# A change to a kernel

A Trainium2 kernel in raw Bass. Each change is traced through the code before it is run; then its result is given, and at the end why.

## The inputs

The reference program's inputs, by name, type and shape:

~~~text
x: float32 [64, 128, 256]
adj: int32 [64, 128, 128]
L0_gnn_attn_w: float32 [3, 512]
L0_gnn_attn_b: float32 [3]
L0_gnn_W1: float32 [3, 256, 1024]
L0_gnn_b1: float32 [3, 1024]
L0_gnn_W2: float32 [3, 1024, 256]
L0_gnn_b2: float32 [3, 256]
L0_gnn_g1: float32 [3, 256]
L0_gnn_beta1: float32 [3, 256]
L0_gnn_g2: float32 [3, 256]
L0_gnn_beta2: float32 [3, 256]
L1_gnn_W: float32 [256, 256]
L1_gnn_a: float32 [512, 1]
L2_gnn_weights: float32 [2, 256, 256]
L2_gnn_bias: float32 [16, 256]
L3_gnn_W: float32 [256, 256]
L3_gnn_b: float32 [256]
L3_gnn_attn: float32 [256, 256]
~~~

## The kernel

This version passes the check below. Parts that the changes do not touch are left out, as marked.

~~~python
import concourse.bass as bass
from concourse import mybir
from contextlib import ExitStack
F32, F16, BF16, I32 = mybir.dt.float32, mybir.dt.float16, mybir.dt.bfloat16, mybir.dt.int32
ALU, ACT, AX = mybir.AluOpType, mybir.ActivationFunctionType, mybir.AxisListType
B, N, D = 64, 128, 256
G = 4
NG = B // G
T = G * N
L = 3
KD = D // 128
H = 4 * D
KH = H // 128
STEPS = L * NG
EPS = 1e-5
SLOPE = 0.2
FAR = 9e15
WS = 64.0
HB = 3
PT_AT = 2
NG_FIRST = 4
PIECES = 4 * (L - 1)
AGG_AT = 6
def first_network(nc, xs, ident, half, bank, x, adj, attn_w, attn_b, w1, b1_down, w2, b2, g1, beta1, g2, beta2, g1_down, beta1_down):
    ctx = ExitStack()
    with ctx:
        def sb(name, shape, dt=F32):
            return ctx.enter_context(nc.sbuf_tensor(name, shape, dt))
        def sem(name):
            return ctx.enter_context(nc.semaphore(name))
# ... lines 31 to 41 left out
        b1c = sb("b1c", [128, L, KH])
        g1c = sb("g1c", [128, L, KD])
# ... lines 44 to 77 left out
        ff = bank[3:5]
        agg = bank[5:7]
        sp = bank[7]
        def pair(banks, g):
            return banks[g // 2][:, (g % 2) * D:(g % 2 + 1) * D]
        cols_in = sem("cols_in")
        cut_in = sem("cut_in")
# ... lines 85 to 98 left out
        w_used = sem("w_used")
        shift_ready = sem("shift_ready")
        b1_ready = sem("b1_ready")
        g1c_ready = sem("g1c_ready")
        w_split = sem("w_split")
        const_ready = sem("const_ready")
# ... lines 105 to 136 left out
        def piece_place(p):
            return p // 2 % (L - 1) + 1, p >= 2 * (L - 1), p % 2
        def piece_of(p):
            l, second, half_ = piece_place(p)
            if not second:
                return w1[l, 128 * half_:128 * (half_ + 1), :]
            return w2[l, 512 * half_:512 * (half_ + 1), :].rearrange("(k p) d -> p k d", p=128)
        def halves_of(p):
            l, second, half_ = piece_place(p)
            if not second:
                return w1h[:, l, half_, :], w1l[:, l, half_, :], g1c[:, l, half_:half_ + 1]
            return tuple(w[:, l, half_ * (KH // 2):(half_ + 1) * (KH // 2), :].rearrange("p k d -> p (k d)")
                         for w in (w2h, w2l)) + (WS,)
        @block.sync
        def _(eng):
            def load_x(g, b):
                eng.dma_start(xs[:, g, :, :], x[g].rearrange("g n d -> n g d")).then_inc(x_in[b], 16)
            def load_adj(b):
                for i in range(2):
                    eng.dma_start(adji[b][:, i, :, :], adj[2 * b + i].rearrange("g i j -> i g j"))\
                       .then_inc(adj_in[b], 16)
            def load_late_adj(g):
                eng.dma_start(late_adj[:, :, :], adj[g].rearrange("g i j -> i g j")).then_inc(late_adj_in, 16)
            load_x(0, 0)
            load_adj(0)
            eng.dma_start(stage[:, 0:2048].rearrange("p (k h) -> p k h", k=KD),
                          w1[0].rearrange("(k p) h -> p k h", p=128)).then_inc(w_in[0], 16)
            eng.dma_start(stage[:, 2048:4096].rearrange("p (k d) -> p k d", k=KH),
                          w2[0].rearrange("(k p) d -> p k d", p=128)).then_inc(w_in[1], 16)
            load_x(1, 1)
# ... lines 167 to 177 left out
            for g in range(NG_FIRST + 1, NG):
# ... lines 179 to 181 left out
                if piece < PIECES:
                    eng.wait_ge(late_low, piece - 1)
                    if piece == 2:
                        eng.wait_ge(shift_ready, 2)
                    eng.dma_start(late[:, piece % 2, :] if piece < 2 * KD else
                                  late[:, piece % 2, :].rearrange("p (k d) -> p k d", d=D),
                                  piece_of(piece)).then_inc(late_in[piece % 2], 16)
# ... lines 189 to 192 left out
        def _(eng):
# ... lines 194 to 199 left out
            eng.memset(one[:, :], 1.0).then_inc(one_ready, 1)
            eng.tensor_scalar(off_diag[:, :], ident[:, :], 1.0, FAR, ALU.subtract, ALU.mult).then_inc(init_chain, 1)
            for tile, src in ((g1b, g1), (betab, beta1), (junk_b2, b2), (g2b, g2), (beta2b, beta2)):
                eng.dma_start(tile[:, :, :] if tile is not junk_b2 else tile, src.partition_broadcast(128))\
                   .then_inc(gain_in, 16)
            eng.wait_ge(gain_in, 16 * 5)
            eng.tensor_tensor(out=betab[:, :, :], in0=betab[:, :, :], in1=junk_b2, op=ALU.add)\
               .then_inc(hb_chain, 1)
            def wide(t, l):
                return t[:, l, :].unsqueeze(1).to_broadcast([128, G, D])
            def root(var_ready, rstd_ready, ve, rstd, s):
                eng.wait_ge(var_ready, s + 1)
                eng.tensor_tensor(out=rstd[:, :], in0=ve[:, :], in1=half[:, :], op=ALU.pow).then_inc(rstd_ready, 1)
            def gain1(s, l):
                eng.wait_ge(z_ready, s + 1)
                eng.tensor_tensor(out=hb[:, s & 1, :, :], in0=z[:, :, :], in1=wide(g1b, l), op=ALU.mult)\
                   .then_inc(hb_chain, 1)
                eng.wait_ge(hb_chain, s + 2)
                eng.tensor_tensor(out=hb[:, s & 1, :, :], in0=hb[:, s & 1, :, :], in1=wide(betab, l), op=ALU.add)\
                   .then_inc(hb_ready, 1)
            def gain2(s, slot, l):
                eng.wait_ge(z2_ready, s + 1)
                eng.tensor_tensor(out=xs[:, slot, :, :], in0=z2[:, :, :], in1=wide(g2b, l), op=ALU.mult)\
                   .then_inc(x_chain, 1)
                eng.wait_ge(x_chain, s + 1)
                eng.tensor_tensor(out=xs[:, slot, :, :], in0=xs[:, slot, :, :], in1=wide(beta2b, l), op=ALU.add)\
                   .then_inc(x_stored, 1)
            def late_low_half(p):
                high, low, _ = halves_of(p)
                eng.wait_ge(late_high, p + 1)
                eng.tensor_tensor(out=low, in0=late[:, p % 2, :], in1=high, op=ALU.subtract).then_inc(late_low, 1)
            def late_mask(n):
                eng.wait_ge(late_edge_ready, 2 * n + 2)
                eng.tensor_tensor(out=mask[:, n + NG_FIRST, :, :], in0=late_edge[:, :, :],
                                  in1=off_diag[:, :].unsqueeze(1).to_broadcast([128, G, N]), op=ALU.mult)\
                   .then_inc(late_mask_done, 1)
            root(var1_ready, rstd1_ready, ve1, rstd1, 0)
            eng.wait_ge(shift_ready, L)
            eng.wait_ge(init_chain, 2)
            gain1(0, 0)
            def step(t, first=False, last=False, masks=False, piece=None):
                if not first:
                    u = t - 1
                    root(var2_ready, rstd2_ready, ve2, rstd2, u)
                    gain2(u, u & (NG - 1), layer(u))
                if masks:
                    late_mask(t - 1)
                if piece is not None:
                    late_low_half(piece)
                if not last:
                    s = t + 1
                    root(var1_ready, rstd1_ready, ve1, rstd1, s)
                    gain1(s, layer(s))
# ... lines 253 to 263 left out
        def _(eng):
            eng.dma_start(aw[:, :, :], attn_w.partition_broadcast(128)).then_inc(cols_in, 16)
            eng.dma_start(ab[:, :], attn_b.partition_broadcast(128)).then_inc(cols_in, 16)
            for tile, src in ((g1c, g1_down), (beta1c, beta1_down), (b1c, b1_down)):
                eng.dma_start(tile[:, :, :], src).then_inc(cut_in, 16)
            eng.wait_ge(g1c_ready, 1)
            eng.wait_ge(w_in[0], 16)
            for k in range(KD):
                eng.activation(w1h[:, 0, k, :], stage[:, H * k:H * (k + 1)], ACT.Copy,
                               scale=g1c[:, 0, k:k + 1]).then_inc(w_used, 1)
            eng.wait_ge(w_in[1], 16)
            eng.activation(w2h[:, 0, :, :].rearrange("p k h -> p (k h)"), stage[:, KD * H:2 * KD * H],
                           ACT.Copy, scale=WS).then_inc(w_used, 1)
            def late_high_half(p):
                high, _, scale = halves_of(p)
                eng.wait_ge(late_in[p % 2], 16 * (p // 2 + 1))
                if p < KD:
                    eng.wait_ge(shift_ready, 2)
                eng.activation(late[:, p % 2, :], late[:, p % 2, :], ACT.Copy, scale=scale).then_inc(late_scaled, 1)
                eng.wait_ge(late_scaled, p + 1)
                eng.activation(high, late[:, p % 2, :], ACT.Copy).then_inc(late_high, 1)
            def late_edges(n):
                eng.wait_ge(late_adj_in, 16 * (n + 1))
                wait(eng, late_mask_done, n)
                eng.activation(late_edge[:, :, :], late_adj[:, :, :], ACT.Relu).then_inc(late_edge_ready, 1)
                eng.wait_ge(late_edge_ready, 2 * n + 1)
                eng.activation(late_edge[:, :, :], late_edge[:, :, :], ACT.Relu, scale=-1.0, bias=one[:, 0:1])\
                   .then_inc(late_edge_ready, 1)
            def exps(s):
                eng.wait_ge(scores_ready, s + 1)
                for g in range(G):
                    ins = eng.activation(v[:, g, :], v[:, g, :], ACT.Exp, bias=nm[:, g:g + 1],
                                         accum_out=rs[:, g:g + 1])
                ins.then_inc(exp_done, 1)
            def heads(s):
                for k in range(KD):
                    eng.wait_ge(ht_ready, KD * s + k + 1)
                    eng.activation(ht[:, 0, k, :], agg[k][:, :], ACT.Copy).then_inc(hth_done, 1)
            def pt_copy(s):
                eng.wait_ge(pt_ready, s + 1)
                eng.activation(pts[:, :, :].rearrange("p g n -> p (g n)"), sp[:, :], ACT.Copy).then_inc(pt_copied, 1)
            def gelus(t, l, first=False, more=1):
                if not first:
                    eng.wait_ge(ff_ready, G * t)
                for m in range(KH):
                    eng.wait_ge(hid_ready, KH * t + m + 1)
                    if not (first and m < HB):
                        eng.wait_ge(gl_done, KH * t + reuse(m))
                    eng.activation(g32[:, m % HB, :], hid[m % HB][:, :], ACT.Gelu, scale=1.0 / WS,
                                   bias=b1c[:, l, m:m + 1]).then_inc(gelu_done, 1)
                    eng.wait_ge(gelu_done, KH * t + m + 1)
                    eng.activation(gt[:, 0, m, :], g32[:, m % HB, :], ACT.Copy).then_inc(gh_done, 1)
                    if m == PT_AT and more:
                        pt_copy(t + 1)
            exps(0)
            pt_copy(0)
            heads(0)
            exps(1)
            eng.wait_ge(b1_ready, L)
            gelus(0, 0, first=True)
            heads(1)
            exps(2)
            eng.wait_ge(one_ready, 1)
            late_edges(0)
            late_high_half(0)
            for t in range(1, PIECES):
                gelus(t, layer(t))
                late_edges(t)
                late_high_half(t)
                heads(t + 1)
                exps(t + 2)
            with eng.Fori(PIECES, NG - NG_FIRST) as t:
                gelus(t, layer(t))
                late_edges(t)
                heads(t + 1)
                exps(t + 2)
            with eng.Fori(NG - NG_FIRST, STEPS - 2) as t:
                gelus(t, layer(t))
                heads(t + 1)
                exps(t + 2)
            gelus(STEPS - 2, L - 1)
            heads(STEPS - 1)
            gelus(STEPS - 1, L - 1, more=0)
        @block.tensor
        def _(eng):
            def spread(s):
                eng.wait_ge(cols_done, 2 * G * (s + 1))
                for g in range(G):
                    ins = eng.transpose(sp[:, g * N:(g + 1) * N], sij[:, G + g:G + g + 1].to_broadcast([128, 128]),
                                        ident[:, :])
                ins.then_inc(spread_ready, 1)
            def turn(s):
                eng.wait_ge(exp_done, s + 1)
                for g in range(G):
                    ins = eng.transpose(sp[:, g * N:(g + 1) * N], v[:, g, :], ident[:, :])
                ins.then_inc(pt_ready, 1)
            def gather(s, slot, first=False):
                eng.wait_ge(pt_copied, s + 1)
                eng.wait_ge(x_ready, s + 1)
                if not first:
                    eng.wait_ge(htl_done, KD * s)
                for g in range(G):
                    eng.matmul(pair(agg, g), pts[:, g, :], xs[:, slot, g, :], start=True, stop=True)\
                       .then_inc(agg_ready, 1)
            def shift(l):
                tile = (stage, late[:, :, :].rearrange("p k h -> p (k h)"), last_w1)[l]
                for ready in ((w_in[0],), late_in, (last_in,))[l]:
                    eng.wait_ge(ready, 16)
                for m in range(KH):
                    for k in range(KD):
                        ins = eng.matmul(ff[0][:, KH * l + m:KH * l + m + 1], tile[:, H * k + 128 * m:H * k + 128 * (m + 1)],
                                         beta1c[:, l, k:k + 1], start=(k == 0), stop=(k == KD - 1))
                ins.then_inc(shift_ready, 1)
            def heads(s):
                eng.wait_ge(z_ready, s + 1)
                for k in range(KD):
                    for g in range(G):
                        ins = eng.transpose(agg[k][:, g * N:(g + 1) * N], z[:, g, k * 128:(k + 1) * 128], ident[:, :])
                    ins.then_inc(ht_ready, 1)
            def up(t, l, first, more):
                for m in range(KH):
                    if m == 0:
                        eng.wait_ge(htl_done, KD * (t + 1))
                    if not (first and m < HB):
                        eng.wait_ge(gelu_done, KH * t + reuse(m))
                    n = 0
                    for k in range(KD):
                        for w, a in ((w1h, 0), (w1h, 1), (w1l, 0)):
                            ins = eng.matmul(hid[m % HB][:, :], w[:, l, k, m * 128:(m + 1) * 128], ht[:, a, k, :],
                                             start=(n == 0), stop=(n == 3 * KD - 1))
                            n += 1
                    ins.then_inc(hid_ready, 1)
                    if m == PT_AT and more >= 1:
                        turn(t + 1)
                    if m == AGG_AT and more >= 1:
                        gather(t + 1, (t + 1) & (NG - 1))
            def down(t, l, g, first=False):
                if g == 0:
                    eng.wait_ge(b1_ready, L) if first else eng.wait_ge(z2_ready, t)
                for k in range(KH):
                    eng.wait_ge(gh_done, KH * t + k + 1) if g == 0 else None
                    eng.wait_ge(gl_done, KH * t + k + 1) if g == 0 else None
                    for a, w in ((0, w2h), (0, w2l), (1, w2h)):
                        ins = eng.matmul(pair(ff, g), gt[:, a, k, g * N:(g + 1) * N], w[:, l, k, :],
                                         start=(k == 0 and a == 0 and w is w2h), stop=(k == KH - 1 and a == 1))
                ins.then_inc(ff_ready, 1)
            eng.wait_ge(const_ready, 2)
            eng.wait_ge(cut_in, 16 * 3)
            shift(0)
            spread(0)
            shift(1)
            turn(0)
            gather(0, 0, first=True)
            shift(2)
            heads(0)
            spread(1)
            def step(t, l, first=False, more=2):
                up(t, l, first, more)
                for g in range(G):
                    down(t, l, g, first)
                    if g == 1 and more >= 2:
                        spread(t + 2)
                    if g == G - 2 and more >= 1:
                        heads(t + 1)
            eng.wait_ge(w_used, KD + 1)
            eng.wait_ge(w_split, KD + 1)
            step(0, 0, first=True)
            with eng.Fori(1, STEPS - 2) as t:
                step(t, layer(t))
            step(STEPS - 2, L - 1, more=1)
            step(STEPS - 1, L - 1, more=0)
        @block.vector
        def _(eng):
            def low_halves():
                for k in range(KD):
                    eng.wait_ge(w_used, k + 1)
                    eng.scalar_tensor_tensor(out=w1l[:, 0, k, :], in0=stage[:, H * k:H * (k + 1)],
                                             scalar=g1c[:, 0, k:k + 1], in1=w1h[:, 0, k, :],
                                             op0=ALU.mult, op1=ALU.subtract).then_inc(w_split, 1)
                eng.wait_ge(w_used, KD + 1)
                eng.scalar_tensor_tensor(out=w2l[:, 0, :, :].rearrange("p k h -> p (k h)"),
                                         in0=stage[:, KD * H:2 * KD * H], scalar=WS,
                                         in1=w2h[:, 0, :, :].rearrange("p k h -> p (k h)"),
                                         op0=ALU.mult, op1=ALU.subtract).then_inc(w_split, 1)
            def first_mask(g):
                eng.wait_ge(adj_in[g // 2], 32)
                if g:
                    eng.wait_ge(mask_chain, 2 * g)
                eng.scalar_tensor_tensor(out=edge, in0=adji[g // 2][:, g % 2, :, :], scalar=0.0,
                                         in1=ident[:, :].unsqueeze(1).to_broadcast([128, G, N]),
                                         op0=ALU.is_gt, op1=ALU.max).then_inc(mask_chain, 1)
                eng.wait_ge(mask_chain, 2 * g + 1)
                eng.tensor_scalar(mask[:, g, :, :], edge, 1.0, FAR, ALU.subtract, ALU.mult).then_inc(mask_chain, 1)
            def shift(l):
                eng.wait_ge(shift_ready, l + 1)
                eng.tensor_tensor(out=b1c[:, l, :], in0=b1c[:, l, :], in1=ff[0][:, KH * l:KH * (l + 1)], op=ALU.add)\
                   .then_inc(b1_ready, 1)
            eng.wait_ge(cut_in, 16 * 3)
            eng.tensor_scalar(g1c[:, :, :], g1c[:, :, :], WS, None, ALU.mult).then_inc(g1c_ready, 1)
            eng.wait_ge(const_ready, 2)
            eng.wait_ge(cols_in, 32)
            def cols(s, slot, l, graphs=range(G), first=False):
                eng.wait_ge(x_ready, s + 1)
                for g in graphs:
                    for a in range(2):
                        if not first or g:
                            eng.wait_ge(cols_done, 2 * G * s + 2 * g + a - 1)
                        ins = eng.scalar_tensor_tensor(out=junk[:, a, :], in0=xs[:, slot, g, :], scalar=1.0,
                                                       in1=aw[:, l, a * D:(a + 1) * D], op0=ALU.mult, op1=ALU.mult,
                                                       accum_out=sij[:, a * G + g:a * G + g + 1])
                        ins.then_inc(cols_done, 1)
            def scores(s, l):
                eng.wait_ge(cols_done, 2 * G * (s + 1))
                eng.wait_ge(spread_ready, s + 1)
                eng.scalar_tensor_tensor(out=v[:, :, :], in0=sp[:, :].rearrange("p (g n) -> p g n", g=G),
                                         scalar=ab[:, l:l + 1] if isinstance(l, int) else ab[:, bass.ds(l, 1)],
                                         in1=sij[:, 0:G].unsqueeze(2).to_broadcast([128, G, N]),
                                         op0=ALU.add, op1=ALU.add).then_inc(score_chain, 1)
            def scores_end(s, slot):
                eng.wait_ge(score_chain, 3 * s + 1)
                eng.scalar_tensor_tensor(out=v[:, :, :], in0=v[:, :, :], scalar=SLOPE, in1=v[:, :, :],
                                         op0=ALU.mult, op1=ALU.max).then_inc(score_chain, 1)
                eng.wait_ge(score_chain, 3 * s + 2)
                eng.tensor_tensor(out=v[:, :, :], in0=v[:, :, :], in1=mask[:, slot, :, :], op=ALU.add)\
                   .then_inc(score_chain, 1)
                eng.wait_ge(score_chain, 3 * s + 3)
                eng.tensor_reduce(nm[:, :], v[:, :, :], AX.X, ALU.max, negate=True).then_inc(scores_ready, 1)
            def recip(s):
                eng.wait_ge(exp_done, s + 1)
                eng.reciprocal(rinv[:, :], rs[:, :]).then_inc(rinv_ready, 1)
            def moments(zt, st, mv, ve, chain, base, var_ready):
                for g in range(G):
                    eng.wait_ge(chain, base + G + g)
                    eng.bn_stats(st[:, g, :], zt[:, g, :]).then_inc(chain, 1)
                    if g:
                        ins = eng.bn_aggr(mv[:, g - 1, :], st[:, g - 1, :])
                ins.then_inc(chain, 1)
                eng.wait_ge(chain, base + 2 * G + 1)
                eng.tensor_scalar(ve[:, 0:G - 1], mv[:, 0:G - 1, 1], EPS, None, ALU.add)
                eng.bn_aggr(mv[:, G - 1, :], st[:, G - 1, :]).then_inc(chain, 1)
                eng.wait_ge(chain, base + 2 * G + 2)
                eng.tensor_scalar(ve[:, G - 1:G], mv[:, G - 1:G, 1], EPS, None, ALU.add).then_inc(var_ready, 1)
            def gathered(s, slot, graphs=range(G), first=False):
                if not first and 0 in graphs:
                    eng.wait_ge(hb_ready, s)
                    eng.wait_ge(ht_ready, KD * s)
                eng.wait_ge(rinv_ready, s + 1)
                for g in graphs:
                    eng.wait_ge(agg_ready, G * s + g // 2 * 2 + 2)
                    eng.scalar_tensor_tensor(out=z[:, g, :], in0=pair(agg, g), scalar=rinv[:, g:g + 1],
                                             in1=xs[:, slot, g, :], op0=ALU.mult, op1=ALU.add).then_inc(ln1_chain, 1)
            def norm1(s):
                moments(z, st1, mv1, ve1, ln1_chain, (2 * G + 2) * s, var1_ready)
            def norm1_end(s):
                eng.wait_ge(rstd1_ready, s + 1)
                for g in range(G):
                    ins = eng.tensor_scalar(z[:, g, :], z[:, g, :], mv1[:, g, 0:1], rstd1[:, g:g + 1],
                                            ALU.subtract, ALU.mult)
                ins.then_inc(z_ready, 1)
            def head_low(s):
                for k in range(KD):
                    eng.wait_ge(hth_done, KD * s + k + 1)
                    eng.tensor_tensor(out=ht[:, 1, k, :], in0=agg[k][:, :], in1=ht[:, 0, k, :], op=ALU.subtract)\
                       .then_inc(htl_done, 1)
            def gelu_low(t, m):
                eng.wait_ge(gh_done, KH * t + m + 1)
                eng.tensor_tensor(out=gt[:, 1, m, :], in0=g32[:, m % HB, :], in1=gt[:, 0, m, :], op=ALU.subtract)\
                   .then_inc(gl_done, 1)
            def residual2(t, i, first=False):
                if i == 0:
                    eng.wait_ge(hb_ready, t + 1)
                    if not first:
                        eng.wait_ge(x_stored, t)
                eng.wait_ge(ff_ready, G * t + 2 * i + 2)
                eng.scalar_tensor_tensor(out=z2[:, 2 * i:2 * i + 2, :].rearrange("p g d -> p (g d)"),
                                         in0=ff[i][:, :], scalar=1.0 / WS,
                                         in1=hb[:, t & 1, 2 * i:2 * i + 2, :].rearrange("p g d -> p (g d)"),
                                         op0=ALU.mult, op1=ALU.add).then_inc(ln2_chain, 2)
            def norm2(t):
                moments(z2, st2, mv2, ve2, ln2_chain, (2 * G + 2) * t, var2_ready)
            def norm2_end(t):
                eng.wait_ge(rstd2_ready, t + 1)
                for g in range(G):
                    ins = eng.tensor_scalar(z2[:, g, :], z2[:, g, :], mv2[:, g, 0:1], rstd2[:, g:g + 1],
                                            ALU.subtract, ALU.mult)
                ins.then_inc(z2_ready, 1)
            cols(0, 0, 0, first=True)
            first_mask(0)
            scores(0, 0)
            eng.wait_ge(mask_chain, 2)
            scores_end(0, 0)
            for g in range(1, NG_FIRST):
                first_mask(g)
            low_halves()
            eng.wait_ge(mask_chain, 2 * NG_FIRST)
            recip(0)
            gathered(0, 0, first=True)
            norm1(0)
            norm1_end(0)
            head_low(0)
            cols(1, 1, 0)
            scores(1, 0)
            scores_end(1, 1)
            for l in range(L):
                shift(l)
            def step(t, first=False, more=2):
                if not first:
                    residual2(t - 1, 1)
                    norm2(t - 1)
                gelu_low(t, 0)
                gelu_low(t, 1)
                if not first:
                    norm2_end(t - 1)
                for m in range(2, KH):
                    if m == KH - 1 and more >= 1:
                        gathered(t + 1, (t + 1) & (NG - 1), (0,))
                    gelu_low(t, m)
                    if m >= KH - 1 - G and m < KH - 1 and more >= 2:
                        cols(t + 2, (t + 2) & (NG - 1), layer(t + 2), [m - (KH - 1 - G)])
                    if m == KH - 3 and more >= 1:
                        recip(t + 1)
                if more >= 1:
                    gathered(t + 1, (t + 1) & (NG - 1), range(1, G))
                    norm1(t + 1)
                if more >= 2:
                    scores(t + 2, layer(t + 2))
                if more >= 1:
                    norm1_end(t + 1)
                if more >= 2:
                    scores_end(t + 2, (t + 2) & (NG - 1))
                if more >= 1:
                    head_low(t + 1)
                residual2(t, 0, first)
# ... lines 597 to 604 left out
def wait(eng, sem, value):
    if not isinstance(value, int) or value > 0:
        eng.wait_ge(sem, value)
def other_networks(nc, xs, ident, half, bank, x, adj, w1g, a1g, w2g, bias, w3, b3_down, attn3, out):
    ctx = ExitStack()
    with ctx:
        def sb(name, shape, dt=F32):
            return ctx.enter_context(nc.sbuf_tensor(name, shape, dt))
        sems = {}
        def sem(name):
            sems[name] = ctx.enter_context(nc.semaphore(name))
            return sems[name]
# ... lines 617 to 668 left out
        class Norm:
            def __init__(self, name):
# ... lines 671 to 674 left out
                self.drop = sb(name + "_drop", [128, G])
                self.shift = sb(name + "_shift", [128, G])
                self.chain = sem(name + "_chain")
                self.var_ready = sem(name + "_var_ready")
                self.rstd_ready = sem(name + "_rstd_ready")
                self.done = sem(name + "_done")
                self.drop_ready = sem(name + "_drop_ready")
                self.shift_ready = sem(name + "_shift_ready")
        n1, n2, n3, n4 = Norm("n1"), Norm("n2"), Norm("n3"), Norm("n4")
        fp, fs = bank[0:2], bank[2]
        mp = bank[3:5]
        bp, bs = bank[5:7], bank[7]
        def pair(banks, g):
            return banks[g // 2][:, (g % 2) * D:(g % 2 + 1) * D]
        def flat(t):
            return t[:, :, :].rearrange("p a b -> p (a b)")
        def half_of(t, i):
            return t[:, 2 * i:2 * i + 2, :].rearrange("p g d -> p (g d)")
# ... lines 693 to 738 left out
        def steps(eng, step):
            for i in range(-3, 3):
                step(i, i % 2)
            with eng.Fori(0, (NG - 6) // 2) as h:
                step(2 * h + 3, 1)
                step(2 * h + 4, 0)
            for i in range(NG - 3, NG + 1):
                step(i, i % 2)
        def there(s):
            return not isinstance(s, int) or 0 <= s < NG
# ... lines 749 to 762 left out
            def load(s, b):
                eng.dma_start(adji[:, b, :, :], adj[s].rearrange("g i j -> i g j")).then_inc(adj_in[b], 16)
                eng.dma_start(xin[:, b, :, :], x[s].rearrange("g n d -> n g d")).then_inc(x_in[b], 16)
            def store(s):
                eng.wait_ge(n4.done, s + 1)
                eng.dma_start(out[s].rearrange("g n d -> n g d"), y[:, :, :]).then_inc(out_done, 16)
# ... lines 769 to 784 left out
        def _(eng):
# ... lines 786 to 789 left out
            eng.affine_select(out=pick[:, :, :], in_=pick[:, :, :], compare_op=ALU.not_equal, fill=1.0,
                              base=0, pattern=[[1, 4], [-1, 32]], channel_multiplier=0).then_inc(const_ready, 1)
            def root(n, s, shift=False):
                if there(s):
                    eng.wait_ge(n.var_ready, s + 1)
                    eng.tensor_tensor(out=n.rstd[:, :], in0=n.ve[:, :], in1=half[:, :], op=ALU.pow)\
                       .then_inc(n.rstd_ready, 1)
                    if shift:
                        eng.tensor_scalar(n.drop[:, :], n.mv[:, :, 0], -1.0, None, ALU.mult)\
                           .then_inc(n.drop_ready, 1)
                        eng.wait_ge(n.rstd_ready, s + 1)
                        eng.wait_ge(n.drop_ready, s + 1)
                        eng.tensor_tensor(out=n.shift[:, :], in0=n.drop[:, :], in1=n.rstd[:, :], op=ALU.mult)\
                           .then_inc(n.shift_ready, 1)
            def enter(s, b):
                if there(s):
                    eng.wait_ge(adj_in[b], 16 * (s // 2 + 1) if isinstance(s, int) else ((s >> 1) + 1) * 16)
                    wait(eng, n1.done, s)
                    wait(eng, bscores, s - 3)
                    eng.tensor_copy(lab[:, s & 3, :, :], adji[:, b, :, :]).then_inc(lab_ready, 1)
                    eng.wait_ge(x_in[b], 16 * (s // 2 + 1) if isinstance(s, int) else ((s >> 1) + 1) * 16)
                    eng.tensor_tensor(out=r1[:, :, :], in0=xin[:, b, :, :], in1=xs[:, s, :, :], op=ALU.add)\
                       .then_inc(r1_ready, 1)
            def add_pos(s, total, total_ready, pos, pos_ready, raw):
                if there(s):
                    eng.wait_ge(total_ready, s + 1)
                    eng.wait_ge(pos_ready, s + 1)
                    eng.tensor_tensor(out=total[:, :, :], in0=total[:, :, :], in1=pos[:, :, :], op=ALU.add)\
                       .then_inc(raw, 1)
            def step(i, own):
                root(n3, i)
                enter(i + 3, 1 - own)
                add_pos(i - 1, y, bsum, posb, bpos, y_raw)
                root(n2, i + 1)
                root(n1, i + 3, shift=True)
                root(n4, i - 1, shift=True)
                add_pos(i + 2, r2, fsum, posf, fpos, u2_raw)
            steps(eng, step)
        @block.scalar
        def _(eng):
            eng.wait_ge(par_in, 16 * 10)
            def banks_out(s, banks, ready, dst, done, bias_col=None):
                if there(s):
                    for k in range(2):
                        eng.wait_ge(ready, 2 * s + k + 1)
                        if bias_col is None:
                            eng.activation(dst(k), banks[k][:, :], ACT.Copy).then_inc(done, 1)
                        else:
                            eng.activation(dst(k), banks[k][:, :], ACT.Identity, bias=bias_col[:, k:k + 1])\
                               .then_inc(done, 1)
            def one_out(s, src, ready, dst, done):
                if there(s):
                    eng.wait_ge(ready, s + 1)
                    eng.activation(dst, src, ACT.Copy).then_inc(done, 1)
            def exps(s, vt, nm, rs, scores_ready, done):
                if there(s):
                    eng.wait_ge(scores_ready, s + 1)
                    for g in range(G):
                        ins = eng.activation(vt[:, g, :], vt[:, g, :], ACT.Exp, bias=nm[:, g:g + 1],
                                             accum_out=rs[:, g:g + 1])
                    ins.then_inc(done, 1)
            def elu(s, banks, agg_ready, ri, ri_ready, pos, pos_ready, neg, neg_ready, expn, raw):
                if there(s):
                    eng.wait_ge(ri_ready, s + 1)
                    wait(eng, raw, s)
                    for g in range(G):
                        eng.wait_ge(agg_ready, G * s + g // 2 * 2 + 2)
                        eng.wait_ge(neg_ready, 2 * s + g // 2 + 1)
                        ins = eng.activation(pos[:, g, :], pair(banks, g), ACT.Relu, scale=ri[:, g:g + 1])
                    ins.then_inc(pos_ready, 1)
                    eng.activation(flat(neg), flat(neg), ACT.Exp).then_inc(expn, 1)
# ... lines 861 to 873 left out
            def normed(s, n, src, dst, readers, graphs=range(G)):
                if there(s):
                    eng.wait_ge(n.shift_ready, s + 1)
                    for reader, count in readers:
                        wait(eng, reader, count)
                    for g in graphs:
                        ins = eng.activation(dst[:, g, :], src[:, g, :], ACT.Identity, scale=n.rstd[:, g:g + 1],
                                             bias=n.shift[:, g:g + 1])
                    if graphs[-1] == G - 1:
                        ins.then_inc(n.done, 1)
            def step(i, own):
                banks_out(i + 2, fp, u1_turned, lambda k: u1t[:, k, :], u1t_done)
                normed(i - 2, n4, y, y, [], (2, 3))
                one_out(i + 1, mp[0][:, :].bitcast(BF16)[:, 0:T], lab_turned, labt[:, :], labt_done)
                elu_alone(i - 1)
                banks_out(i + 2, fp, wh_ready, lambda k: half_of(wh, k), wh_done)
                banks_out(i, bp, u3_turned, lambda k: u3t[:, k, :], u3t_done)
                one_out(i + 2, fs[:, 0:2 * G], ec_ready, ec[:, :], ec_done)
                banks_out(i, bp, hht_ready, lambda k: hht[:, k, :], hht_done, bc)
                one_out(i + 1, mp[1][:, :], cnt_ready, cnt[:, :], cnt_done)
                exps(i + 2, vf, nmf, rsf, fscores, fexp)
                banks_out(i, bp, hat_ready, lambda k: hat[:, k, :], hat_done)
                banks_out(i + 1, mp, u2_turned, lambda k: u2t[:, k, :], u2t_done)
                one_out(i + 2, fs[:, :], fturn, flat(ptf), fturn_done)
                banks_out(i, bp, hh_ready, lambda k: half_of(hh, k), hh_done)
                exps(i, vb, nmb, rsb, bscores, bexp)
                elu(i + 2, fp, fagg, rif, fri, posf, fpos, negf, fneg, fexpn, u2_raw)
                one_out(i, bs[:, :], bturn, flat(ptb), bturn_done)
                normed(i + 3, n1, r1, u1[1 - own], [(fsum, i + 2), (u1_turned, 2 * (i + 2))])
                normed(i - 1, n4, y, y, [], (0, 1))
# ... lines 904 to 906 left out
        def _(eng):
# ... lines 908 to 910 left out
            def turn_features(s, src, src_ready, banks, turned, bank_free, free_count):
                if there(s):
                    eng.wait_ge(src_ready, s + 1)
                    wait(eng, bank_free, free_count)
                    for k in range(KD):
                        for g in range(G):
                            ins = eng.transpose(banks[k][:, g * N:(g + 1) * N], src[:, g, k * 128:(k + 1) * 128],
                                                ident[:, :])
                        ins.then_inc(turned, 1)
            def turn_probs(s, src, src_ready, bank_, turned):
                if there(s):
                    eng.wait_ge(src_ready, s + 1)
                    for g in range(G):
                        ins = eng.transpose(bank_[:, g * N:(g + 1) * N], src[:, g, :], ident[:, :])
                    ins.then_inc(turned, 1)
            def turn_labels(s):
                if there(s):
                    eng.wait_ge(lab_ready, s + 1)
                    wait(eng, r3_ready, 2 * s)
                    for g in range(G):
                        ins = eng.transpose(mp[0][:, :].bitcast(BF16)[:, g * N:(g + 1) * N],
                                            lab[:, s & 3, g, :], identb[:, :])
                    ins.then_inc(lab_turned, 1)
            def project(s):
                if there(s):
                    eng.wait_ge(u1t_done, 2 * s + 2)
                    for g in range(G):
                        for k in range(KD):
                            ins = eng.matmul(pair(fp, g), u1t[:, k, g * N:(g + 1) * N], wf[:, k, :],
                                             start=(k == 0), stop=(k == KD - 1))
                        if g % 2:
                            ins.then_inc(wh_ready, 1)
            def score_columns(s):
                if there(s):
                    wait(eng, fturn_done, s)
                    for g in range(G):
                        for k in range(KD):
                            ins = eng.matmul(fs[:, 2 * g:2 * g + 2], u1t[:, k, g * N:(g + 1) * N], wa[:, k, :],
                                             start=(k == 0), stop=(k == KD - 1))
                    ins.then_inc(ec_ready, 1)
            def spread(s):
                if there(s):
                    eng.wait_ge(ec_done, s + 1)
                    for g in range(G):
                        ins = eng.transpose(fs[:, g * N:(g + 1) * N],
                                            ec[:, 2 * g + 1:2 * g + 2].to_broadcast([128, 128]), ident[:, :])
                    ins.then_inc(fspread, 1)
            def gather(s, pt, pt_done, feats, feats_done, feats_count, banks, ready, graphs=range(G)):
                if there(s):
                    eng.wait_ge(pt_done, s + 1)
                    eng.wait_ge(feats_done, feats_count)
                    for g in graphs:
                        eng.matmul(pair(banks, g), pt[:, g, :], feats[:, g, :], start=True, stop=True)\
                           .then_inc(ready, 1)
            def count(s):
                if there(s):
                    for q in range(4):
                        eng.wait_ge(hot_ready, 4 * s + q + 1)
                        for c in range(4):
                            ins = eng.matmul(mp[1][32 * c:32 * c + 32, :], pick[:, q, :], hot[:, 4 * q + c, :],
                                             start=(q == 0), stop=(q == 3), tile_position=(0, 32 * c))
                    ins.then_inc(cnt_ready, 1)
            def mid(s, a):
                if there(s):
                    eng.wait_ge(u2t_done, 2 * s + 2)
                    eng.wait_ge(cnt_done, s + 1)
                    for g in (2 * a, 2 * a + 1):
                        for k in range(KD):
                            eng.matmul(pair(mp, g), u2t[:, k, g * N:(g + 1) * N], wm[:, k, :],
                                       start=(k == 0), stop=False)
                        ins = eng.matmul(pair(mp, g), cnt[:, g * N:(g + 1) * N], biasm[:, :], start=False, stop=True)
                        if g % 2:
                            ins.then_inc(mout, 1)
            def across(s, o, w, src, src_done, done):
                if there(s):
                    eng.wait_ge(src_done, 2 * s + 2)
                    for k in range(KD):
                        ins = eng.matmul(bp[o][:, :], w[:, k, o * 128:(o + 1) * 128], src[:, k, :],
                                         start=(k == 0), stop=(k == KD - 1))
                    ins.then_inc(done, 1)
            def turn_back(s):
                if there(s):
                    eng.wait_ge(hat_done, 2 * s + 2)
                    for g in range(G):
                        for k in range(KD):
                            ins = eng.transpose(pair(bp, g)[:, k * 128:(k + 1) * 128], hht[:, k, g * N:(g + 1) * N],
                                                ident[:, :])
                        if g % 2:
                            ins.then_inc(hh_ready, 1)
            def back_scores(s):
                if there(s):
                    wait(eng, bturn_done, s)
                    eng.wait_ge(hat_done, 2 * s + 2)
                    for g in range(G):
                        for k in range(KD):
                            ins = eng.matmul(bs[:, g * N:(g + 1) * N], hat[:, k, g * N:(g + 1) * N],
                                             hht[:, k, g * N:(g + 1) * N], start=(k == 0), stop=(k == KD - 1))
                    ins.then_inc(bsc, 1)
            def step(i, own):
                f, m, b = i + 2, i + 1, i
                gather(b - 1, ptb, bturn_done, hh, hh_done, 2 * b, bp, bagg, (0, 1))
                turn_features(f, u1[own], n1.done, fp, u1_turned, fpos, f)
                gather(b - 1, ptb, bturn_done, hh, hh_done, 2 * b, bp, bagg, (2, 3))
                turn_labels(m)
                project(f)
                turn_features(b, u3[own], n3.done, bp, u3_turned, bpos, b)
                score_columns(f)
                across(b, 0, wb, u3t, u3t_done, hht_ready)
                spread(f)
                across(b, 1, wb, u3t, u3t_done, hht_ready)
                count(m)
                across(b, 0, wat, hht, hht_done, hat_ready)
                across(b, 1, wat, hht, hht_done, hat_ready)
                if there(m):
                    eng.wait_ge(labt_done, m + 1)
                    eng.wait_ge(cnt_done, m + 1)
                turn_features(m, u2, n2.done, mp, u2_turned, r3_ready, 2 * m)
                back_scores(b)
                turn_probs(f, vf, ftop, fs, fturn)
                turn_back(b)
                gather(f, ptf, fturn_done, wh, wh_done, 2 * f + 2, fp, fagg)
                mid(m, 0)
                turn_probs(b, vb, bexp, bs, bturn)
                mid(m, 1)
            steps(eng, step)
        @block.vector
        def _(eng):
            eng.wait_ge(par_in, 16 * 10)
            eng.tensor_tensor(out=flat(wm), in0=wm2[:, 0, :, :].rearrange("p k o -> p (k o)"),
                              in1=wm2[:, 1, :, :].rearrange("p k o -> p (k o)"), op=ALU.add).then_inc(wa_ready, 1)
            for k in range(KD):
                for a in range(2):
# ... lines 1043 to 1063 left out
            def normed(s, n, src, dst, readers=()):
                if there(s):
                    eng.wait_ge(n.rstd_ready, s + 1)
                    for reader, count in readers:
                        wait(eng, reader, count)
                    for g in range(G):
                        ins = eng.tensor_scalar(dst[:, g, :], src[:, g, :], n.mv[:, g, 0:1], n.rstd[:, g:g + 1],
                                                ALU.subtract, ALU.mult)
                    ins.then_inc(n.done, 1)
            def hots(s, part):
                if there(s):
                    eng.wait_ge(labt_done, s + 1)
                    wait(eng, cnt_ready, s)
                    for l in range(4 * part, 4 * part + 4):
                        ins = eng.tensor_scalar(hot[:, l, :], labt[:, :], float(l), None, ALU.is_equal)
                    ins.then_inc(hot_ready, 1)
            def front_scores(s):
                if there(s):
# ... lines 1082 to 1086 left out
                    eng.tensor_tensor(out=vf[:, :, :], in0=fs[:, :].rearrange("p (g n) -> p g n", g=G),
                                      in1=src, op=ALU.add).then_inc(fchain, 1)
                    eng.wait_ge(fchain, 4 * s + 2)
                    eng.scalar_tensor_tensor(out=vf[:, :, :], in0=vf[:, :, :], scalar=SLOPE, in1=vf[:, :, :],
                                             op0=ALU.mult, op1=ALU.max).then_inc(fchain, 1)
                    eng.wait_ge(fchain, 4 * s + 3)
                    eng.scalar_tensor_tensor(out=vf[:, :, :], in0=mkf[:, :, :], scalar=FAR / 3e38, in1=vf[:, :, :],
                                             op0=ALU.mult, op1=ALU.add).then_inc(fchain, 1)
                    eng.wait_ge(fchain, 4 * s + 4)
                    eng.tensor_reduce(nmf[:, :], vf[:, :, :], AX.X, ALU.max, negate=True).then_inc(fscores, 1)
# ... lines 1097 to 1118 left out
            def negatives(s, banks, agg_ready, ri, ri_ready, neg, neg_ready):
                if there(s):
                    eng.wait_ge(ri_ready, s + 1)
                    for g in range(G):
                        eng.wait_ge(agg_ready, G * s + g // 2 * 2 + 2)
                        ins = eng.tensor_scalar(neg[:, g, :], pair(banks, g), ri[:, g:g + 1], 0.0, ALU.mult, ALU.min)
                        if g % 2:
                            ins.then_inc(neg_ready, 1)
            def less_one(s, neg, expn, base, dst, sum_ready, readers=()):
                if there(s):
                    eng.wait_ge(expn, s + 1)
                    for reader, count in readers:
                        wait(eng, reader, count)
                    eng.scalar_tensor_tensor(out=flat(dst), in0=flat(neg), scalar=-1.0, in1=flat(base),
                                             op0=ALU.add, op1=ALU.add).then_inc(sum_ready, 1)
            def mid_sum(s):
                if there(s):
                    for k in range(2):
                        eng.wait_ge(mout, 2 * s + k + 1)
                        eng.scalar_tensor_tensor(out=half_of(r3, k), in0=half_of(u2, k), scalar=2.0,
                                                 in1=mp[k][:, :], op0=ALU.mult, op1=ALU.add).then_inc(r3_ready, 1)
            def back_softmax(s):
                if there(s):
                    eng.tensor_scalar(mkb[:, :, :], lab[:, s & 3, :, :], 0.0, -3e38, ALU.is_equal, ALU.mult)\
                       .then_inc(bchain, 1)
                    eng.wait_ge(bchain, 2 * s + 1)
                    wait(eng, bturn, s)
                    eng.wait_ge(bsc, s + 1)
                    eng.tensor_tensor(out=vb[:, :, :], in0=mkb[:, :, :],
                                      in1=bs[:, :].rearrange("p (g n) -> p g n", g=G), op=ALU.add).then_inc(bchain, 1)
                    eng.wait_ge(bchain, 2 * s + 2)
                    eng.tensor_reduce(nmb[:, :], vb[:, :, :], AX.X, ALU.max, negate=True).then_inc(bscores, 1)
            def back_recip(s):
                if there(s):
                    eng.wait_ge(bexp, s + 1)
                    eng.reciprocal(rib[:, :], rsb[:, :]).then_inc(bri, 1)
                    eng.wait_ge(bri, 2 * s + 1)
                    eng.tensor_scalar(rib_less[:, :], rib[:, :], -1.0, None, ALU.mult).then_inc(bri, 1)
            def step(i, own):
                f, m, b = i + 2, i + 1, i
                if there(b):
                    eng.wait_ge(r3_ready, 2 * b + 2)
                moments(b, n3, r3, n2.done)
                hots(m, 0)
                normed(b, n3, r3, u3[own], [(bsum, b - 1), (u3_turned, 2 * b - 2)])
                hots(m, 1)
                hots(m, 2)
                less_one(b - 1, negb, bexpn, u3[1 - own], y, bsum, [(out_done, 16 * (b - 1))])
                hots(m, 3)
                moments(m, n2, r2, u2_raw)
                front_scores(f)
                normed(m, n2, r2, u2, [(r3_ready, 2 * m), (u2_turned, 2 * m)])
                largest(f)
                back_softmax(b)
                moments(f + 1, n1, r1, r1_ready)
                negatives(f, fp, fagg, rif, fri, negf, fneg)
                back_recip(b)
                moments(b - 1, n4, y, y_raw)
                less_one(f, negf, fexpn, u1[own], r2, fsum, [(n2.done, f)])
                mid_sum(m)
            steps(eng, step)
def layer(s):
    return s // NG if isinstance(s, int) else (s >> (NG.bit_length() - 1)).with_bounds(min_val=0, max_val=L - 1)
def reuse(m):
    held = [i for i in range(KH) if i % HB == m % HB]
    return m - HB + 1 if m >= HB else held[-1] - KH + 1
def build(nc, x, adj, first, others, out):
    with (
        nc.sbuf_tensor("xs", [128, NG, G, D], F32) as xs,
        nc.sbuf_tensor("ident", [128, 128], F32) as ident,
        nc.sbuf_tensor("half", [128, G], F32) as half,
        ExitStack() as ctx,
    ):
        bank = [ctx.enter_context(nc.psum_tensor(f"bank{i}", [128, T], F32)) for i in range(8)]
        first_network(nc, xs, ident, half, bank, x, adj, *first)
        other_networks(nc, xs, ident, half, bank, x, adj, *others, out)
def kernel(**inputs):
# ... lines 1196 to 1200 left out
    def give(name, shape=None, order=None, as_name=None):
        a = np.asarray(inputs[name])
        if shape:
            a = a.reshape(shape)
        if order:
            a = a.transpose(order)
        name = "in_" + (as_name or name)
        arrays[name] = np.ascontiguousarray(a)
        return nc.dram_tensor(name, a.shape, mybir.dt.from_np(a.dtype), kind="ExternalInput").ap()
    def down(name):
        return give(name, (L, -1, 128), (2, 0, 1), name + "_down")
# ... lines 1212 to 1221 left out
    out = nc.dram_tensor("out", (NG, G, N, D), F32, kind="ExternalOutput").ap()
# ... lines 1223 to 1226 left out
~~~

## The check

Each version is built for the chip and then run in the instruction-level simulator with its race detector on. The run must end, and the outputs must be finite and agree with the reference within bounds. A version can fail by a data race, a semaphore race, a deadlock, NaN or inf, wrong values, a read of memory that it has not written, or a refusal by the build. The simulator fills memory that was never written with NaN and refuses most reads of bytes that still belong to an earlier tile.

## Change 1, to the kernel above

~~~diff
--- before.py
+++ after.py
@@ -319,7 +319,7 @@
             pt_copy(0)
             heads(0)
             exps(1)
-            eng.wait_ge(b1_ready, L)
+            eng.wait_ge(b1_ready, 1)
             gelus(0, 0, first=True)
             heads(1)
             exps(2)
@@ -367,6 +367,7 @@
                        .then_inc(agg_ready, 1)
             def shift(l):
                 tile = (stage, late[:, :, :].rearrange("p k h -> p (k h)"), last_w1)[l]
+                eng.wait_ge(cut_in, 16 * 3)
                 for ready in ((w_in[0],), late_in, (last_in,))[l]:
                     eng.wait_ge(ready, 16)
                 for m in range(KH):
@@ -408,14 +409,13 @@
                                          start=(k == 0 and a == 0 and w is w2h), stop=(k == KH - 1 and a == 1))
                 ins.then_inc(ff_ready, 1)
             eng.wait_ge(const_ready, 2)
-            eng.wait_ge(cut_in, 16 * 3)
+            spread(0)
             shift(0)
-            spread(0)
-            shift(1)
             turn(0)
             gather(0, 0, first=True)
+            shift(1)
+            heads(0)
             shift(2)
-            heads(0)
             spread(1)
             def step(t, l, first=False, more=2):
                 up(t, l, first, more)
@@ -458,8 +458,6 @@
                 eng.wait_ge(shift_ready, l + 1)
                 eng.tensor_tensor(out=b1c[:, l, :], in0=b1c[:, l, :], in1=ff[0][:, KH * l:KH * (l + 1)], op=ALU.add)\
                    .then_inc(b1_ready, 1)
-            eng.wait_ge(cut_in, 16 * 3)
-            eng.tensor_scalar(g1c[:, :, :], g1c[:, :, :], WS, None, ALU.mult).then_inc(g1c_ready, 1)
             eng.wait_ge(const_ready, 2)
             eng.wait_ge(cols_in, 32)
             def cols(s, slot, l, graphs=range(G), first=False):
@@ -549,6 +547,8 @@
                 ins.then_inc(z2_ready, 1)
             cols(0, 0, 0, first=True)
             first_mask(0)
+            eng.wait_ge(cut_in, 16 * 3)
+            eng.tensor_scalar(g1c[:, :, :], g1c[:, :, :], WS, None, ALU.mult).then_inc(g1c_ready, 1)
             scores(0, 0)
             eng.wait_ge(mask_chain, 2)
             scores_end(0, 0)
@@ -561,10 +561,11 @@
             norm1(0)
             norm1_end(0)
             head_low(0)
+            shift(0)
             cols(1, 1, 0)
             scores(1, 0)
             scores_end(1, 1)
-            for l in range(L):
+            for l in range(1, L):
                 shift(l)
             def step(t, first=False, more=2):
                 if not first:
~~~

### Trace

1. Hunks in order.
 - ACT, before `gelus(0, 0, first=True)`: the `b1_ready` wait falls from L=3 to 1 (b1c).
 - PE `shift(l)`: gains `eng.wait_ge(cut_in, 16 * 3)`.
 - PE prologue: the order becomes spread(0), shift(0), turn(0), gather(0), shift(1), heads(0), shift(2), spread(1). This touches sp=bank 7, ff[0]=bank 3 and agg=banks 5 and 6.
 - DVE: the `cut_in` wait and the g1c scaling move from the start to after `first_mask(0)`.
 - DVE: shift(0) moves directly behind head_low(0), and the later loop becomes l=1,2.

2. Can gelus(0) read an unready b1c? It reads `b1c[:, l, m:m + 1]` with l=0. DVE shift(0) writes b1c[:,0,:] and makes b1_ready 1. DVE shift(1) and shift(2) write b1c[:,1,:] and b1c[:,2,:], which are disjoint. Layer 1 is first read at t=16. By then gelus(1) has already waited for `ff_ready` 4, which follows the `eng.wait_ge(b1_ready, L)` in PE down(0). Closed.

3. Could gelus(0) now write memory that PE shift(2) still reads? Its first activation waits for hid_ready 1, from up(0), issued on PE after shift(2). The Trainium skill's TensorE page says matmuls start and complete in program order, so shift(2) is over by then.

4. Are cut_in's tiles loaded before use? ACT sends three DMAs of 16 each, 48 in all. PE `shift` waits for 48 before reading beta1c. DVE waits for 48 before scaling g1c, and its later read of b1c in shift(0) follows that wait. ACT waits for g1c_ready before w1h, and low_halves comes behind w_used. Closed.

5. Does the new order deadlock?
 - DVE cols(0) makes cols_done 8, and PE spread(0) waits for 8 and gives spread_ready 1.
 - DVE scales g1c without needing PE, so ACT gets g1c_ready, fills w1h and w2h, and reaches exps(0).
 - DVE scores(0) needs spread_ready 1, now available before PE shift(0). turn(0) needs exp_done 1 and gather(0) needs pt_copied 1, both obtainable.
 - heads(0) needs z_ready 1, and DVE head_low(0) needs hth_done 2, from ACT heads(0) after ht_ready 2.
 - DVE shift(0) needs only shift_ready 1, long since given. DVE scores(1) needs spread_ready 2, after PE shift(2), which waits for last_in and nothing from DVE.
 No cycle in the printed lines.

6. Is late overwritten before shift(1) reads it? Sync piece 2 waits for `shift_ready` 2, and ACT's scaling for p=0,1 waits for 2. PE shift(0) and shift(1) still give 1 and 2 in that order. Closed. The declaration of last_w1 is among the omitted lines, so whether it shares bytes with ht is not decided here.

7. Who touches bank 3 in the prologue? PE shift(l) writes `ff[0][:, KH * l + m:...]`: columns 0-7, 8-15 and 16-23 for l=0,1,2, on all 128 partitions. DVE shift(l) reads `ff[0][:, KH * l:KH * (l + 1)]`. Before the change, DVE shift(0) followed head_low(0), hence hth_done 2, ht_ready 2 and PE heads(0), with all three PE shifts ahead of it. Bank 3 was therefore quiet.

8. Does that chain still cover shift(2)? Now ht_ready 2 proves only shift(0), shift(1) and heads(0). PE goes from heads(0) to shift(2), whose only waits are cut_in 48 and last_in 16; it does not wait for b1_ready. DVE passes head_low(0), finds shift_ready ≥ 1, and reads columns 0-7 of bank 3. PE's 16 matmuls write columns 16-23 of the same bank in the same four quadrants. Neither waits for the other. Columns are disjoint, but the Trainium skill's PSUM page says a TensorE write and a VectorE read on one bank and quadrant collide even at disjoint columns, with wrong reads possible. No line closes this.

9. What of DVE shift(1) and shift(2)? They follow scores(1,0), whose `spread_ready` wait for 2 comes from spread(1), behind PE shift(2). They are safe. down(0) waits for b1_ready 3 before writing ff, so that edge is safe too. The hole is only shift(0) against PE shift(2).

10. Weighing: semaphore counts, deadlock and b1c contents close. The one fault found is the unordered access to PSUM bank 3, PE shift(2) writing while DVE shift(0) reads. It needs no special data, and no semaphore orders the pair on any schedule, though actual overlap depends on when last_w1 arrives. The forecast is a data race reported as a PSUM bank conflict in the prologue.

Verdict before the run: it fails with a data race (chance of passing: 10 in 100).

### Result

The version failed with a data race.

~~~text
PsumBankConflict: PSUM bank conflict (core 0): DVE READ(bank3) and the earlier PE WRITE(bank3) both use PSUM bank 3, partitions 0-31, and nothing orders them: the earlier instruction is PE instruction #63 and engine DVE is only synchronized with PE instructions through #52.
Prior Instruction I-1448 :  PE Matmult out=[dt.float32@bank3_set+21:[[512, 128], [1, 1]]] in=[dt.float32@beta1c_set+4:[[6, 128], [1, 1]], dt.float32@hb_set+640:[[2048, 128], [1, 128]]] start_tensor_calc=True stop_tensor_calc=False tile_size=(128, 128) tile_position=(0, 0) 
Current Instruction I-2532 : DVE TensorTensor wait:S[shift_ready]>=1 out=[dt.float32@b1c_set:[[24, 128], [1, 8]]] in=[dt.float32@b1c_set:[[24, 128], [1, 8]], dt.float32@bank3_set:[[512, 128], [1, 8]]] op=AluOpType.add  update:S[b1_ready]++1
~~~

## Trying a fix

Step 8 found it: the prior write bank3_set+21 is PE shift(2), m=5, k=0; the current read is DVE shift(0), whose shift_ready wait of 1 leaves DVE synchronized only through PE #52, before #63. DVE must wait for all L shifts; PE and ACT keep the change's order.

~~~diff
--- before.py
+++ after.py
@@ -456,5 +456,5 @@
                 eng.tensor_scalar(mask[:, g, :, :], edge, 1.0, FAR, ALU.subtract, ALU.mult).then_inc(mask_chain, 1)
             def shift(l):
-                eng.wait_ge(shift_ready, l + 1)
+                eng.wait_ge(shift_ready, L)
                 eng.tensor_tensor(out=b1c[:, l, :], in0=b1c[:, l, :], in1=ff[0][:, KH * l:KH * (l + 1)], op=ALU.add)\
                    .then_inc(b1_ready, 1)
~~~

A count of 3 puts every prologue write to bank 3 before each DVE read, and down(0) still waits for b1_ready 3. PE shift(2) needs only cut_in, last_in and the earlier PE work through heads(0), whose z_ready DVE gives before waiting, so no cycle appears. ACT's wait for b1_ready 1 still covers layer 0 alone. The remaining risk is a second fault in reused memory whose declarations are left out; it seems small. Chance of passing: 88 in 100.

The patched version passed the check.

The run confirms that a wait for all L shifts ends the conflict and that the prologue completes without deadlock; the patched version was not run on a chip. The patch cures the fault. For l=1 and 2 the raised count adds nothing, since `scores(1, 0)` already implies it. It gives up the overlap of DVE `cols(1, 1, 0)` with PE shift(2). Putting shift(2) back ahead of `heads(0)` on PE would also mend it (not run). One sentence before the run needs care: the wait for shift_ready 1 alone reaches only the end of PE shift(0), instruction #20. Instruction #52 is the last transpose of `heads(0)`, and DVE reaches it through ht_ready 2 and hth_done 2 in `head_low(0)`.

## Why change 1 failed

The deciding rule, from the PSUM page of the Trainium skill: two engines that access one bank and quadrant at the same time collide even at disjoint columns. Before the change two things protected DVE's read: `shift(2)` stood before `heads(0)` on PE, and DVE ran its shifts after `scores(1, 0)`, whose spread_ready wait also lies behind shift(2). A chip could be harmed when the two overlap in time (not run).

The trace in hindsight. The trace's forecast was right. Step 8 decided it: "ht_ready 2 proves only shift(0), shift(1) and heads(0)", and it holds, as do its column ranges. Step 6 left the placement of last_w1 open because its declaration is not printed; the message shows the operand of the shift(2) matmul in hb_set, which settles that it shares bytes with hb, not whether it touches ht. Step 5's freedom from deadlock is supported by the patched version, which keeps the same order of calls.

To carry over. When a reader of PSUM is moved earlier, or a matmul group is moved behind the handoff that used to cover it, list every access by another engine to that bank in the quadrants read, not only to the columns read, and find the semaphore, with the queue order behind it, that orders each one.
